# A change to a kernel

A Trainium2 kernel in raw Bass. Each change is traced through the code before it is run; then its result is given, and at the end why.

## The inputs

The reference program's inputs, by name, type and shape:

~~~text
x: float32 [3125, 256]
src: int32 [100000]
dst: int32 [100000]
L0_gnn_w_in: float32 [256, 256]
L0_gnn_b_in: float32 [256]
L0_gnn_ln1_g: float32 [2, 256]
L0_gnn_ln1_b: float32 [2, 256]
L0_gnn_ln2_g: float32 [2, 256]
L0_gnn_ln2_b: float32 [2, 256]
L0_gnn_wq: float32 [2, 256, 256]
L0_gnn_bq: float32 [2, 256]
L0_gnn_wk: float32 [2, 256, 256]
L0_gnn_bk: float32 [2, 256]
L0_gnn_wv: float32 [2, 256, 256]
L0_gnn_bv: float32 [2, 256]
L0_gnn_wo: float32 [2, 256, 256]
L0_gnn_bo: float32 [2, 256]
L0_gnn_w1: float32 [2, 256, 1024]
L0_gnn_b1: float32 [2, 1024]
L0_gnn_w2: float32 [2, 1024, 256]
L0_gnn_b2: float32 [2, 256]
L0_ffn_Wr: float32 [256, 8]
L0_ffn_br: float32 [8]
L0_ffn_W1: float32 [8, 256, 512]
L0_ffn_b1: float32 [8, 512]
L0_ffn_W2: float32 [8, 512, 256]
L0_ffn_b2: float32 [8, 256]
L0_ffn_gamma: float32 [256]
L0_ffn_beta: float32 [256]
~~~

## The kernel

This version passes the check below. Parts that the changes do not touch are left out, as marked.

~~~python
from contextlib import ExitStack
import concourse.bass as bass
from concourse import mybir
ALU = mybir.AluOpType
ACT = mybir.ActivationFunctionType
AX = mybir.AxisListType
F32 = mybir.dt.float32
BF16 = mybir.dt.bfloat16
I32 = mybir.dt.int32
U32 = mybir.dt.uint32
N, D, E = 3125, 256, 100000
H, DH = 8, 32
LAYERS, FFN = 2, 1024
NEXP, FE, TOPK = 8, 512, 2
EPS = 1e-5
CAPACITY = float(-(-(N * 125) // (NEXP * 100)))
P = 128
TN = 125
NT = N // TN
BT = 5
NBATCH = NT // BT
BLK = 512
NBLK = -(-E // BLK)
CH = BLK // P
VG = 4
NG = -(-(NBLK + NT - 1) // VG)
NG += -(NG - 2) % 3
NV = NG * VG
GC = VG * CH
NC = NV * CH
HV = NV // 2
LB = NBLK // 2
BIG = 1e30
ROW = 2 * D
WOFF = D - 2 * H
WCOL = D + 2 * H
QC = D + H
SLOTS = 3
RING = SLOTS * GC * ROW
STEADY = (NG - 2) // SLOTS
USES = [len(range(s, NG, SLOTS)) for s in range(SLOTS)]
assert STEADY * SLOTS + 2 == NG
def hold(eng, sem, value, passed):
    eng.wait_ge(sem, value)
    eng.sem_inc(passed, 1)
class Steps:
    def __init__(self, sem, base=0):
        self.sem, self.base, self.n = sem, base, 0
    def did(self, ins):
        ins.then_inc(self.sem, 1)
        self.n += 1
        return self.n
    def sync(self, eng, n=None):
        eng.wait_ge(self.sem, self.base + (self.n if n is None else n))
PASSES = {
    "in": ["norm", "turn", "proj", "norm", "turn", "qkv"],
    "mid": ["agg", "turn", "proj", "norm", "turn", "mlp", "norm", "turn", "qkv"],
    "last": ["agg", "turn", "proj", "norm", "turn", "mlp", "norm"],
    "moe": ["take", "turn", "mlp", "norm"],
}
def count(kind, *names):
    return sum(s in names for s in PASSES[kind])
PREP_IND = 17
C_SP, C_ENDS, C_XY, C_DM, C_MU, C_ARG, C_SELF = 1, 5, 8, 10, 18, 21, 23
R_MEAN, R_E1, R_E2, R_E3, R_TOPW, R_WEIGHTS = 1, 4, 17, 38, 41, 46
W_STEPS = {"in": 7, "mid": 10, "last": 3}
H_STEPS = {"in": 5, "mid": 5, "last": 5, "moe": 0}
D_STEPS = {"in": 19, "mid": 24, "last": 16, "moe": 21}
def program(nc, A, out):
    ctx = ExitStack()
    with ctx, nc.allow_non_contiguous_dma(reason="index tables and columns of vectors, once"):
        def sb(name, shape, dt=F32):
            return ctx.enter_context(nc.sbuf_tensor(name, shape, dt))
        def sem(name):
            return ctx.enter_context(nc.semaphore(name))
        def scratch(name, shape, dt=F32):
            return nc.dram_tensor(name, shape, dt, kind="Internal").ap()
# ... lines 78 to 86 left out
        ring = sb("ring", [P, RING])
# ... lines 88 to 102 left out
        ones = sb("ones", [P, P])
# ... lines 104 to 128 left out
        small = sb("small", [P, 64])
# ... lines 130 to 134 left out
        def part(n, p=P):
            nonlocal o
            v = ring[0:p, o:o + n]
            o += n
            return v
        up_T = part(FFN // P * BT * TN).rearrange("p (f n) -> p f n", f=FFN // P)
        kv_b = part(BT * ROW, TN).rearrange("p (j c) -> p j c", j=BT)
        tok = part(BT * D, TN).rearrange("p (j c) -> p j c", j=BT)
        tok_T = part(2 * BT * TN).rearrange("p (a n) -> p a n", a=2)
        qf = part(BT * QC, TN).rearrange("p (j c) -> p j c", j=BT)
        qr = part(BT * QC, TN).rearrange("p (j c) -> p j c", j=BT)
        x_in = part(BT * D, TN).rearrange("p (j c) -> p j c", j=BT)
        h_b = part(BT * D, TN).rearrange("p (j c) -> p j c", j=BT)
        own_v = part(BT * D, TN).rearrange("p (j c) -> p j c", j=BT)
        h_spare = kv_b.rearrange("p j c -> p (j c)")[:, 0:BT * D].rearrange("p (j c) -> p j c", j=BT)
        h_n = {"mid": x_in, "last": h_spare, "moe": h_spare}
        w_qkv = part(2 * 3 * D).rearrange("p (a n) -> p a n", a=2)
        w_sq = part(2 * D).rearrange("p (a n) -> p a n", a=2)
        w_up = part(2 * FFN).rearrange("p (a n) -> p a n", a=2)
        w_down = part(FFN // P * D).rearrange("p (f n) -> p f n", f=FFN // P)
        row_qkv, row_sq, row_down = part(3 * D, 1), part(D, 1), part(D, 1)
        assert o <= RING
        o = 0
        e_i = part(2 * 2 * BLK, HV).rearrange("p (a m e) -> p a m e", a=2, m=2)
        e_src = part(2 * BLK, HV).rearrange("p (m e) -> p m e", m=2)
        e_dst = part(2 * BLK, HV).rearrange("p (m e) -> p m e", m=2)
        e_val = part(2 * BLK, HV).rearrange("p (m e) -> p m e", m=2)
        e_key = part(2 * BLK, HV).rearrange("p (m e) -> p m e", m=2)
        e_dl = part(2 * BLK, HV).rearrange("p (m e) -> p m e", m=2)
        e_prev = part(2 * BLK, HV).rearrange("p (m e) -> p m e", m=2)
# ... lines 165 to 176 left out
        bank = [ctx.enter_context(nc.psum_tensor(f"bank{i}", [P, 512], F32)) for i in range(8)]
# ... lines 178 to 184 left out
        S = {n: sem(n) for n in (
# ... lines 186 to 189 left out
            "ch_dve", "ch_pe", "ch_act", "ix_staged", "w_ready", "d_ready", "agg", "agg_used", "edge_step", "route",
            "route_dma", "route_pe", "route_act", "chosen")}
        gath = [[sem(f"gath{g}{q}") for q in range(VG)] for g in range(SLOTS)]
        PS = {k: {n: sem(f"{n}_{k}") for n in (
            "x_in", "x_late", "out_free", "head", "stat", "rs_ready", "rs_step", "dve", "tok", "turned", "evac", "mm", "bank_free", "up", "gelu", "kvc", "done")}
            for k in PASSES}
        CH_DVE, CH_PE, CH_ACT = 23, 5, 4
        W_TOTAL = {"in": 10, "mid": 26, "last": 34}
        PASS_NO = {"in": 0, "mid": 1, "last": 2, "moe": 3}
        b2_rows = x_in[0:1, 0:TOPK, :]
        MLP_CUT = ((0, 3 * TN), (3 * TN, 2 * TN))
        def tiles_of(engine, visit, n):
            _, t = nc.values_load_multi_w_load_instructions(
                t_row[0:1, bass.ds(visit, n)], engines=[engine], min_val=0, max_val=NT - 1,
                skip_runtime_bounds_check_because="t_row is a count cut off at NT - 1")
            return t
        def in_slots(eng, group, begun=False):
            if not begun:
                for k in range(SLOTS):
                    group(k, k, True)
            with eng.Fori(1, STEADY) as i:
                for u in range(SLOTS):
                    group(i * SLOTS + u, u, False)
            for k in (NG - 2, NG - 1):
                group(k, k % SLOTS, False)
        def in_steps(eng, step):
            def fixed(k):
                step(k, k % SLOTS, lambda j: (k + j) // SLOTS, k == 0, min(NG - 1 - k, 2))
            fixed(0)
            with eng.Fori(0, STEADY - 1) as i:
                for u in range(1, SLOTS + 1):
                    step(i * SLOTS + u, u % SLOTS, lambda j, u=u: i + (u + j) // SLOTS, False, 2)
            for k in range(NG - 1 - SLOTS, NG):
                fixed(k)
        block = ctx.enter_context(nc.Block())
        vec, ten, sca, gps, syn = nc.vector, nc.tensor, nc.scalar, nc.gpsimd, nc.sync
        @block.sync
        def _(sp):
# ... lines 228 to 236 left out
            for rows, col, pad in ((src_rows, o_load, fill_0), (dst_rows, o_load2, fill_m1)):
                line = rows.rearrange("b e -> (b e)")
                sp.dma_start(line[0:E].rearrange("(p c) -> p c", p=TN), col.bitcast(I32)).then_inc(S["edges_copied"], 16)
                n, k = (NBLK + 1) * BLK - E, BLK
                for at, k in ((E, n - BLK), (E + n - BLK, BLK)):
# ... lines 242 to 244 left out
            sp.dma_start(key_line[:, 1:1 + NC * P].rearrange(by_visit, m=2, p=HV), e_key).then_inc(S["lines_out"], 16)
            sp.dma_start(key_line[:, 0:1], small[0:1, 10:11]).then_inc(S["lines_out"], 16)
            sp.dma_start(key_line[:, NC * P + 1:NC * P + 2], small[0:1, 10:11]).then_inc(S["lines_out"], 16)
            sp.dma_start(dl_line.rearrange(by_visit, m=2, p=HV), b_dl).then_inc(S["lines_out"], 16)
            sp.wait_ge(S["lines_out"], 64)
# ... lines 250 to 258 left out
            sp.dma_start(pen_b.rearrange(by_visit, m=2, p=HV), b_pb).then_inc(S["lines_out"], 16)
            sp.dma_start(pen_f[:, NC * P:NC * P + P], b_pf[0:1, 0, 0:P]).then_inc(S["lines_out"], 16)
            sp.wait_ge(S["lines_out"], 64 + 48)
            for hh in range(H):
                sp.dma_start(kp[hh:hh + 1, :], pen_f.rearrange("a (c e) -> (a e) c", e=P)[0:1, :]).then_inc(S["lines_in"], 16)
            def load_w(kind, layer):
                todo = []
                if kind == "in":
                    todo += [(w_sq[:, :, :], A["L0_gnn_w_in"].rearrange("(a p) n -> p a n", p=P)),
                             (row_sq[:, :], A["L0_gnn_b_in"].rearrange("(a n) -> a n", a=1))]
                else:
                    todo += [(w_sq[:, :, :], A["L0_gnn_wo"][layer].rearrange("(a p) n -> p a n", p=P)),
                             (row_sq[:, :], A["L0_gnn_bo"][layer:layer + 1, :]),
                             (w_up[:, :, :], A["L0_gnn_w1"][layer].rearrange("(a p) n -> p a n", p=P)),
                             (up_bias[:, :], A["L0_gnn_b1"][layer].rearrange("(f p) -> p f", p=P)),
                             (w_down[:, :, :], A["L0_gnn_w2"][layer].rearrange("(f p) n -> p f n", p=P)),
                             (row_down[:, :], A["L0_gnn_b2"][layer:layer + 1, :]),
                             (g_col[:, 2, :], A["L0_gnn_ln2_g"][layer].rearrange("(a p) -> p a", p=P)),
                             (g_col[:, 3, :], A["L0_gnn_ln2_b"][layer].rearrange("(a p) -> p a", p=P))]
                if kind in ("in", "mid"):
                    nl = 0 if kind == "in" else layer + 1
                    for i, n in enumerate("qkv"):
                        todo += [(w_qkv[:, :, i * D:(i + 1) * D], A[f"L0_gnn_w{n}"][nl].rearrange("(a p) n -> p a n", p=P)),
                                 (row_qkv[:, i * D:(i + 1) * D], A[f"L0_gnn_b{n}"][nl:nl + 1, :])]
                    todo += [(g_col[:, 0, :], A["L0_gnn_ln1_g"][nl].rearrange("(a p) -> p a", p=P)),
                             (g_col[:, 1, :], A["L0_gnn_ln1_b"][nl].rearrange("(a p) -> p a", p=P))]
                for o_, i_ in todo:
                    sp.dma_start(o_, i_).then_inc(S["w_in_dma"], 16)
            def dense(kind):
                s, no = PS[kind], PASS_NO[kind]
                n_tok, n_used = count(kind, "turn") * BT, count(kind, "proj", "mlp") * BT
                def rows(t, it, c0=0, c1=None):
                    return t.rearrange("(t p) c -> p t c", p=TN)[:, bass.ds(it * BT, BT), c0:c1]
                def load_x(it):
                    sp.dma_start(x_in[:, :, :], rows(A["x"], it)).then_inc(s["x_late" if kind == "last" else "x_in"], 16)
                def load_h(it):
                    sp.dma_start(h_n[kind][:, :, :], rows(h_dram, it)).then_inc(s["x_in"], 16)
                def load_v(it):
                    sp.dma_start(own_v[:, :, :], rows(kv_in, it, D, ROW)).then_inc(s["x_in"], 16)
                def batch(it, last):
                    if not last:
                        if kind == "in":
                            hold(sp, s["tok"], it * n_tok + BT, S["sp_passed"])
                            load_x(it + 1)
                        if kind in ("mid", "last"):
                            hold(sp, s["tok"], it * n_tok + BT, S["sp_passed"])
                            load_v(it + 1)
                            hold(sp, s["bank_free"], it * n_used + BT + 3, S["sp_passed"])
                            load_h(it + 1)
                        if kind == "last":
                            hold(sp, s["stat"], it * (2 * BT) + 2 * BT, S["sp_passed"])
                            load_x(it + 1)
                    if kind in ("in", "mid"):
                        for j in range(BT):
                            hold(sp, s["kvc"], it * BT + j + 1, S["sp_passed"])
                            sp.dma_start(kv_out.rearrange("(t p) c -> p t c", p=TN)[:, bass.ds(it * BT + j, 1), :],
                                         kv_b[:, j:j + 1, :]).then_inc(S["kv_out"], 16)
                    hold(sp, s["done"], it + 1, S["sp_passed"])
                    if kind == "moe":
                        sp.dma_start(rows(out, it), h_b[:, :, :]).then_inc(S["out_done"], 16)
                        if not last:
                            load_h(it + 1)
                        hold(sp, S["out_done"], it * 16 + 16, s["out_free"])
                    else:
                        sp.dma_start(rows(h_dram, it), h_b[:, :, :]).then_inc(S["h_out"], 16)
                        if kind in ("in", "mid"):
                            hold(sp, S["kv_out"], it * (BT * 16) + (no * NBATCH + 1) * BT * 16, S["sp_passed"])
                        hold(sp, S["h_out"], it * 16 + (no * NBATCH + 1) * 16, s["out_free"])
                sp.sem_inc(s["out_free"], 1)
                if kind in ("mid", "last"):
                    load_v(0)
                if kind != "in":
                    load_h(0)
                if kind in ("in", "last"):
                    load_x(0)
                if kind in ("in", "mid"):
                    tables(no, True)
                with sp.Fori(0, NBATCH - 1) as it:
                    batch(it, False)
                batch(NBATCH - 1, True)
            def tables(layer, begin):
                def group(k, slot, first):
                    if not first:
                        hold(sp, S["agg"], k * VG + (layer * NV - (SLOTS - 1) * VG), S["sp_passed"])
                    t = S[f"tab{slot}"]
                    for hh in range(H):
                        sp.dma_start(pens[hh * GC:(hh + 1) * GC, slot, :, :],
                                     pen_lines[:, bass.ds(k * (GC * P), GC * P)].rearrange("a (c e) -> c a e", e=P)).then_inc(t, 16)
                    sp.dma_start(dt[:, slot, :], dl_line[:, bass.ds(k * (GC * P), GC * P)].to_broadcast([TN, GC * P])).then_inc(t, 16)
                if begin:
                    for k in range(SLOTS):
# ... lines 350 to 363 left out
            sp.wait_ge(S["pass_over"], 2)
            tables(1, False)
            sp.wait_ge(S["edges_over"], 2)
            load_w("last", 1)
            dense("last")
            sp.wait_ge(S["pass_over"], 3)
            r = S["route_dma"]
            sp.dma_start(w_qkv[:, 0, 0:2 * NEXP].rearrange("p (a n) -> p a n", a=2), A["L0_ffn_Wr"].rearrange("(a p) n -> p a n", p=P)).then_inc(r, 16)
            sp.dma_start(row_qkv[:, 0:NEXP], A["L0_ffn_br"].rearrange("(a n) -> a n", a=1)).then_inc(r, 16)
            sp.dma_start(row_qkv[:, D:2 * D], A["L0_ffn_gamma"].rearrange("(a n) -> a n", a=1)).then_inc(r, 16)
            sp.dma_start(row_qkv[:, 2 * D:3 * D], A["L0_ffn_beta"].rearrange("(a n) -> a n", a=1)).then_inc(r, 16)
            sp.wait_ge(S["chosen"], 1)
            f = FE // P
            for i in range(TOPK):
                ex = sp.value_load(exp_ix[0:1, i:i + 1], min_val=0, max_val=NEXP - 1)
                sp.dma_start(w_up[:, :, i * FE:(i + 1) * FE], A["L0_ffn_W1"].rearrange("x (a p) n -> p (x a) n", p=P)[:, bass.ds(ex * 2, 2), :]).then_inc(r, 16)
                sp.dma_start(up_bias[:, i * f:(i + 1) * f], A["L0_ffn_b1"].rearrange("x (f p) -> p (x f)", p=P)[:, bass.ds(ex * f, f)]).then_inc(r, 16)
                sp.dma_start(w_down[:, i * f:(i + 1) * f, :], A["L0_ffn_W2"].rearrange("x (f p) n -> p (x f) n", p=P)[:, bass.ds(ex * f, f), :]).then_inc(r, 16)
                sp.dma_start(b2_rows[:, i, :], A["L0_ffn_b2"][bass.ds(ex, 1), :]).then_inc(r, 16)
            dense("moe")
        @block.gpsimd
        def _(pool):
            c = S["pool_const"]
            gps.iota(iota_f[:, :], pattern=[[1, P]], base=0, channel_multiplier=0, allow_small_or_imprecise_dtypes=True).then_inc(c, 1)
            gps.iota(iota_p[:, :], pattern=[[0, 1]], base=0, channel_multiplier=1, allow_small_or_imprecise_dtypes=True).then_inc(c, 1)
            gps.iota(iota_v, pattern=[[1, NV]], base=0, channel_multiplier=0, allow_small_or_imprecise_dtypes=True).then_inc(c, 1)
            gps.memset(ident[:, :], 0.0).then_inc(c, 1)
            pool.wait_ge(c, 4)
            gps.affine_select(out=ident[:, :], in_=ident[:, :], compare_op=ALU.not_equal, fill=1.0, base=0,
                              pattern=[[-1, P]], channel_multiplier=1).then_inc(c, 1)
            pool.wait_ge(S["blocks"], 1)
            pool.wait_ge(S["edges_copied"], 96)
            for a, rows in enumerate((src_rows, dst_rows)):
                for m in range(2):
                    gps.indirect_dma_start(out=e_i[:, a, m, :].bitcast(I32), out_offset=None, in_=rows,
                                           in_offset=bass.IndirectOffsetOnAxis(ap=small[0:HV, 12 + m:13 + m].bitcast(U32), axis=0)).then_inc(S["rows_in"], 16)
            def dense(kind):
                s, n_norm = PS[kind], count(kind, "norm")
                with pool.Fori(0, NBATCH) as it:
                    for k in range(n_norm):
                        hold(pool, s["stat"], it * (n_norm * BT) + (k + 1) * BT, S["pool_passed"])
                        gps.tensor_scalar(rs[:, :], mv[:, :, 1], EPS, 1.0, ALU.add, ALU.mult).then_inc(s["rs_step"], 1)
                        hold(pool, s["rs_step"], it * n_norm + k + 1, S["pool_passed"])
                        gps.tensor_tensor(rs[:, :], rs[:, :], half[0:TN, :], ALU.pow).then_inc(s["rs_ready"], 1)
            def gathers(layer):
                def group(k, slot, first):
                    if not first:
                        hold(pool, S["agg"], k * VG + (layer * NV - (SLOTS - 1) * VG - VG + 1), S["pool_passed"])
                    gps.tensor_copy(stage_ix[:, slot, :], src_ix[:, bass.ds(k * GC, GC)]).then_inc(S["ix_staged"], 1)
                    hold(pool, S["ix_staged"], k + (layer * NG + 1), S["pool_passed"])
                    for cc in range(GC):
                        if cc and cc % CH == 0 and not first:
                            hold(pool, S["agg"], k * VG + (layer * NV - SLOTS * VG + cc // CH + 1), S["pool_passed"])
                        gps.indirect_dma_start(out=chunk[:, slot, cc, :], out_offset=None, in_=table,
                                               in_offset=bass.IndirectOffsetOnAxis(ap=stage_ix[:, slot, cc:cc + 1], axis=0)).then_inc(gath[slot][cc // CH], 16)
                in_slots(pool, group)
            dense("in")
            pool.wait_ge(S["kv_out"], NT * 16)
            pool.wait_ge(S["pass_over"], 1)
            pool.wait_ge(S["h_out"], NBATCH * 16)
            table = kv_table
            gathers(0)
            dense("mid")
            pool.wait_ge(S["kv_out"], 2 * NT * 16)
            pool.wait_ge(S["pass_over"], 2)
            pool.wait_ge(S["h_out"], 2 * NBATCH * 16)
            table = kv_table2
            gathers(1)
            dense("last")
            dense("moe")
        @block.tensor
        def _(pe):
# ... lines 436 to 448 left out
            mm.then_inc(S["turned_rows"], 1)
            ten.transpose(bank[0][0:H, 256:256 + P], lane_h[:, :], ident[:, :]).then_inc(S["turned_rows"], 1)
            def fold(kind):
                pe.wait_ge(S["w_in_dma"], 16 * W_TOTAL[kind])
# ... lines 453 to 462 left out
            def dense(kind):
                s = PS[kind]
                n_turn, n_mm = count(kind, "turn") * BT, count(kind, "proj", "mlp", "qkv") * BT
                n_used = count(kind, "proj", "mlp") * BT
                n_mlp = FFN // P * 2
                FREE = [2, 3, 3, 4, 5]
                with pe.Fori(0, NBATCH) as it:
                    turn = used = kvc = 0
                    for stage in PASSES[kind]:
                        if stage == "turn":
                            for j in range(BT):
                                pe.wait_ge(s["tok"], it * n_turn + turn + j + 1)
                                if j >= 2:
                                    pe.wait_ge(s["evac"], it * n_turn + turn + j - 1)
                                for a in range(2):
                                    mm = ten.transpose(bank[j % 2][:, a * TN:(a + 1) * TN], tok[:, j, a * P:(a + 1) * P], ident[0:TN, 0:TN])
                                mm.then_inc(s["turned"], 1)
                            turn += BT
                        elif stage == "proj":
                            for j in range(BT):
                                pe.wait_ge(s["evac"], it * n_turn + turn - BT + j + 1)
                                pe.wait_ge(s["bank_free"], it * n_used + used + FREE[j])
                                o_ = bank[4 + j % 3][0:TN, 0:D]
                                ten.matmul(o_, ones[0:1, 0:TN], row_sq[:, :], start=True, stop=False)
                                for a in range(2):
                                    mm = ten.matmul(o_, tok_T[:, a, j * TN:(j + 1) * TN], w_sq[:, a, :], start=False, stop=(a == 1))
                                mm.then_inc(s["mm"], 1)
                            used += BT
                        elif stage == "mlp":
                            pe.wait_ge(s["evac"], it * n_turn + turn)
                            for n in range(n_mlp):
                                f, (c0, cn) = n // 2, MLP_CUT[n % 2]
                                if n >= 4:
                                    pe.wait_ge(s["gelu"], it * n_mlp + n - 3)
                                for a in range(2):
                                    mm = ten.matmul(bank[n % 4][:, 0:cn], w_up[:, a, f * P:(f + 1) * P], tok_T[:, a, c0:c0 + cn], start=(a == 0), stop=(a == 1))
                                mm.then_inc(s["up"], 1)
                            pe.wait_ge(s["gelu"], it * n_mlp + n_mlp)
                            for j in range(BT):
                                pe.wait_ge(s["bank_free"], it * n_used + used + FREE[j])
                                o_ = bank[4 + j % 3][0:TN, 0:D]
                                ten.matmul(o_, ones[0:1, 0:TN], row_down[:, :], start=True, stop=False)
                                for f in range(FFN // P):
                                    mm = ten.matmul(o_, up_T[:, f, j * TN:(j + 1) * TN], w_down[:, f, :], start=False, stop=(f == FFN // P - 1))
                                mm.then_inc(s["mm"], 1)
                            used += BT
                        elif stage == "qkv":
                            for j in range(BT):
                                pe.wait_ge(s["evac"], it * n_turn + turn - BT + j + 1)
                                if j >= 2:
                                    pe.wait_ge(s["kvc"], it * BT + j - 1)
                                for c0, c1, b in ((0, 512, bank[4 + 2 * (j % 2)]), (512, 768, bank[5 + 2 * (j % 2)])):
                                    ten.matmul(b[0:TN, 0:c1 - c0], ones[0:1, 0:TN], row_qkv[:, c0:c1], start=True, stop=False)
                                    for a in range(2):
                                        mm = ten.matmul(b[0:TN, 0:c1 - c0], tok_T[:, a, j * TN:(j + 1) * TN], w_qkv[:, a, c0:c1], start=False, stop=(a == 1))
                                mm.then_inc(s["mm"], 1)
            def edges(layer):
                def queries(k, slot, t, pairs, first=False):
                    gk = k + layer * NG
                    if 0 in pairs:
# ... lines 523 to 535 left out
                def turn_hot(k, slot, v, first):
                    if not (first and v == 0):
                        pe.wait_ge(S["hot_copied"], k * VG + (layer * NV + v))
                    for c4 in range(CH):
                        cc = v * CH + c4
                        mm = ten.transpose(hot_T[:, c4, 0:TN], dt[:, slot, cc * P:(cc + 1) * P], ident_b[0:TN, 0:TN])
                    mm.then_inc(S["hot_turned"], 1)
                def maxima(k, n):
                    pe.wait_ge(S["ch_dve"], (k + layer * NG) * CH_DVE + {1: C_SP, 2: C_ENDS, 3: C_XY}[n])
                    if n == 1:
                        mm = ten.transpose(b_ch[:, 0:P], sp_e[:, :, :].rearrange("p h c -> p (h c)"), ident[:, :])
                    elif n == 2:
                        mm = ten.matmul(b_ch[0:H, 128:160], lane_h[:, :], ends[:, :, :].rearrange("p a c -> p (a c)"), start=True, stop=True)
                    else:
                        mm = ten.matmul(b_ch[:, 160:192], lane_hT[:, :], flows, start=True, stop=True)
                    mm.then_inc(S["ch_pe"], 1)
                def sums(k, slot, v, first=False):
                    gk = k + layer * NG
                    pe.wait_ge(S["hot_copied"], gk * VG + v + 1)
                    pe.wait_ge(S["w_ready"], gk * VG + v + 1)
                    if not (first and v < 2):
                        pe.wait_ge(S["agg_used"], gk * VG + v - 1)
                    for c4 in range(CH):
                        cc = v * CH + c4
                        mm = ten.matmul(b_acc[v % 2][0:TN, 0:WCOL], dhot[:, cc, :], chunk[:, slot, cc, WOFF:ROW], start=(c4 == 0), stop=(c4 == CH - 1))
                    mm.then_inc(S["agg"], 1)
                def step(k, slot, turn, first, left):
# ... lines 563 to 569 left out
                    def ahead(b):
                        if left:
                            queries(k + 1, (slot + 1) % SLOTS, t1, (b,))
                    turn_hot(k, slot, 0, first)
                    ahead(2)
                    pe.wait_ge(S["ch_dve"], gk * CH_DVE + C_MU)
                    ten.matmul(b_ch[0:TN, 192:192 + H], delta[:, :], r_diag[:, :], start=True, stop=True).then_inc(S["ch_pe"], 1)
                    ten.transpose(b_ch[:, 256:256 + P], f_lane[:, :], ident[:, :]).then_inc(S["ch_pe"], 1)
                    turn_hot(k, slot, 1, False)
                    ahead(3)
# ... lines 580 to 629 left out
            mm.then_inc(S["route_pe"], 1)
            ten.matmul(bank[7][0:TN, :], ones[0:1, 0:TN], row_qkv[:, D:3 * D], start=True, stop=True).then_inc(S["route_pe"], 1)
            pe.wait_ge(S["route"], R_TOPW)
            ten.matmul(bank[2][:, 0:TOPK], ones[0:1, :], small[0:1, 62:64], start=True, stop=True).then_inc(S["route_pe"], 1)
            pe.wait_ge(S["route"], R_WEIGHTS)
            dense("moe")
        @block.scalar
        def _(act):
            def dense(kind):
                s = PS[kind]
                n_turn, n_mm = count(kind, "turn") * BT, count(kind, "proj", "mlp", "qkv") * BT
                n_mlp = FFN // P * 2
                with act.Fori(0, NBATCH) as it:
                    turn = mm = 0
                    for stage in PASSES[kind]:
                        if stage == "turn":
                            for j in range(BT):
                                act.wait_ge(s["turned"], it * n_turn + turn + j + 1)
                                sca.activation(tok_T[:, :, j * TN:(j + 1) * TN], bank[j % 2][:, 0:2 * TN].rearrange("p (a n) -> p a n", a=2), ACT.Copy).then_inc(s["evac"], 1)
                            turn += BT
                        elif stage == "mlp":
                            for n in range(n_mlp):
                                f, (c0, cn) = n // 2, MLP_CUT[n % 2]
                                act.wait_ge(s["up"], it * n_mlp + n + 1)
                                sca.activation(up_T[:, f, c0:c0 + cn], bank[n % 4][:, 0:cn], ACT.Gelu, bias=up_bias[:, f:f + 1]).then_inc(s["gelu"], 1)
                        elif stage == "qkv":
                            act.wait_ge(s["out_free"], it + 1)
                            for j in range(BT):
                                act.wait_ge(s["mm"], it * n_mm + mm + j + 1)
                                b0, b1 = bank[4 + 2 * (j % 2)], bank[5 + 2 * (j % 2)]
                                sca.activation(qf[:, j, 0:D], b0[0:TN, 0:D], ACT.Copy)
                                sca.activation(kv_b[:, j, 0:D], b0[0:TN, D:2 * D], ACT.Copy)
                                sca.activation(kv_b[:, j, D:ROW].rearrange("p (d h) -> p h d", h=H),
                                               b1[0:TN, 0:D].rearrange("p (h d) -> p h d", h=H), ACT.Copy).then_inc(s["kvc"], 1)
                        if stage in ("proj", "mlp"):
                            mm += BT
            def edges(layer):
                def copy_self(k, slot):
                    act.wait_ge(S["q_ready"], (k + layer * NG) * (GC // 2) + GC // 2)
                    sca.activation(ss_e[:, slot, :, :].rearrange("p h c -> p c h"), b_ss[:, 0:P].rearrange("p (c h) -> p c h", h=H), ACT.Copy).then_inc(S["ss_copied"], 1)
                def step(k, slot, turn, first, left):
                    gk = k + layer * NG
                    def copy_hot(v):
                        act.wait_ge(S["hot_turned"], gk * VG + v + 1)
                        sca.activation(dhot[:, v * CH:(v + 1) * CH, :], hot_T[:, :, 0:TN], ACT.Copy).then_inc(S["hot_copied"], 1)
# ... lines 675 to 688 left out
                    if left == 2:
                        nn = (slot + 2) % SLOTS
                        act.wait_ge(S[f"tab{nn}"], turn(2) * ((H + 1) * 16) + (layer * USES[nn] + 1) * (H + 1) * 16)
                        sca.activation(dt[:, nn, :], dt[:, nn, :], ACT.Abs, bias=minus_p[0:TN, :]).then_inc(S["dl_abs"], 1)
                        act.wait_ge(S["dl_abs"], k + (layer * (NG - 2) + 1))
                        sca.activation(dt[:, nn, :], dt[:, nn, :], ACT.Relu, bias=ones[0:TN, 0:1], scale=-1.0).then_inc(S["onehot"], 1)
                    if left:
                        copy_self(k + 1, (slot + 1) % SLOTS)
# ... lines 697 to 703 left out
            for n, (at, i_, w, b_) in enumerate(((R_E1, 8, NEXP, 58), (R_E2, 16, NEXP, 58), (R_E3, 60, TOPK, 58))):
                act.wait_ge(S["route"], at)
                sca.activation(small[0:1, i_:i_ + w], small[0:1, i_:i_ + w], ACT.Exp, bias=small[0:1, b_:b_ + 1]).then_inc(S["route_act"], 1)
            dense("moe")
        @block.vector
        def _(v):
            tt, ts = vec.tensor_tensor, vec.tensor_scalar
            vec.memset(fill_m1.bitcast(I32), -1).then_inc(S["pads"], 1)
            vec.memset(fill_0.bitcast(I32), 0).then_inc(S["pads"], 1)
            vec.memset(small[0:1, 10:11], -2.0).then_inc(S["pads"], 1)
            st = Steps(S["prep"])
            def do(ins):
                st.did(ins)
                st.sync(v)
# ... lines 718 to 738 left out
            do(vec.tensor_copy(small[0:HV, 16:18], bank[1][0:HV, 0:2]))
            vec.tensor_copy(small[0:HV, 12:14].bitcast(U32), small[0:HV, 16:18]).then_inc(S["blocks"], 1)
            for m in range(2):
                do(ts(small[0:HV, 18 + m:19 + m], small[0:HV, 16 + m:17 + m], iota_p[0:HV, :], -1.0, ALU.subtract, ALU.mult))
# ... lines 743 to 805 left out
            def dense(kind):
# ... lines 807 to 809 left out
                n_norm = count(kind, "norm")
                n_x = {"in": 16, "mid": 32, "last": 32, "moe": 16}[kind]
                def tiles_of_batch(it):
                    return acc[:, bass.ds(it * (BT * WCOL), BT * WCOL)].rearrange("p (j w) -> p j w", j=BT)
                def norm(it, no, src, dst, ready, st):
                    for j in range(BT):
# ... lines 816 to 818 left out
                        vec.bn_aggr(mv[:, j, :], stat[:, j, :]).then_inc(s["stat"], 1)
                    v.wait_ge(s["stat"], it * (n_norm * BT) + (no + 1) * BT)
                    v.wait_ge(s["rs_ready"], it * n_norm + no + 1)
                    for j in range(BT):
                        ins = ts(dst[:, j, 0:D], src[:, j, :], mv[:, j, 0:1], rs[:, j:j + 1], ALU.subtract, ALU.mult)
                        if ready is None:
                            st.did(ins)
                        else:
                            ins.then_inc(ready, 1)
                def head(it):
                    st = Steps(s["head"], it * H_STEPS[kind])
                    if kind != "moe":
                        v.wait_ge(s["x_in"], it * n_x + n_x)
                    tiles = tiles_of_batch(it)
                    if kind == "in":
                        norm(it, 0, x_in, tok, s["tok"], st)
                    elif kind == "moe":
                        for j in range(BT):
                            vec.tensor_copy(tok[:, j, :], tiles[:, j, 0:D]).then_inc(s["tok"], 1)
                    else:
                        z, own = tiles[:, :, 0:H], tiles[:, :, H:2 * H]
                        val = tiles[:, :, 2 * H:WCOL].rearrange("p j (d h) -> p j d h", h=H)
                        den = small[0:TN, 0:BT * H].rearrange("p (j h) -> p j h", h=H)
                        mine = own_v.rearrange("p j (d h) -> p j d h", h=H)
                        st.did(tt(den, z, own, ALU.add)); st.sync(v)
                        st.did(ts(den, den, 1e-30, None, ALU.max)); st.sync(v)
                        st.did(vec.reciprocal(den, den))
                        st.did(tt(mine, mine, own.rearrange("p j (a h) -> p j a h", a=1).to_broadcast([TN, BT, DH, H]), ALU.mult)); st.sync(v)
                        st.did(tt(mine, mine, val, ALU.add)); st.sync(v)
                        for j in range(BT):
                            tt(tok[:, j, :].rearrange("p (h d) -> p d h", h=H), own_v[:, j, :].rearrange("p (d h) -> p d h", h=H),
                               den[:, j:j + 1, :].to_broadcast([TN, DH, H]), ALU.mult).then_inc(s["tok"], 1)
                    assert st.n == H_STEPS[kind], (kind, st.n)
                def batch(it, last):
                    st = Steps(s["dve"], it * D_STEPS[kind])
                    mm = used = 0
                    norms, turns = int(kind == "in"), 1
                    tiles = tiles_of_batch(it)
                    stages = PASSES[kind][1:]
                    def next_head():
                        if not last:
                            v.wait_ge(s["evac"], it * n_tok + n_tok)
                            head(it + 1)
                    v.wait_ge(s["out_free"], it + 1)
                    if kind == "moe":
                        next_head()
                    for k, stage in enumerate(stages):
                        if stage in ("proj", "mlp"):
                            for j in range(BT):
                                v.wait_ge(s["mm"], it * n_mm + mm + j + 1)
                                r = bank[4 + j % 3][0:TN, 0:D]
                                if kind == "in":
                                    ins = vec.tensor_copy(h_b[:, j, :], r)
                                elif kind == "moe":
                                    ins = tt(tiles[:, j, 0:D], tiles[:, j, 0:D], r, ALU.add)
                                elif stage == "proj":
                                    ins = tt(h_b[:, j, :], h_n[kind][:, j, :], r, ALU.add)
                                else:
                                    ins = tt(h_b[:, j, :], h_b[:, j, :], r, ALU.add)
                                ins.then_inc(s["bank_free"], 1)
                            mm += BT
                            used += BT
                            hold(v, s["bank_free"], it * n_used + used + 3, S["dve_passed"])
                            if kind == "last" and stage == "mlp":
                                v.wait_ge(s["x_late"], it * 16 + 16)
                                st.did(tt(h_b[:, :, :], h_b[:, :, :], x_in[:, :, :], ALU.add)); st.sync(v)
                        elif stage == "norm":
                            feeds = k + 1 < len(stages)
                            src = tiles[:, :, 0:D] if kind == "moe" else h_b
                            dst = tok if feeds else h_b if kind == "moe" else tiles
                            norm(it, norms, src, dst, s["tok"] if feeds else None, st)
                            norms += 1
                            if feeds:
                                turns += 1
                                if turns == n_tok // BT:
                                    next_head()
                            else:
                                st.sync(v)
                        elif stage == "qkv":
                            for j in range(BT):
                                v.wait_ge(s["kvc"], it * BT + j + 1)
                                st.did(tt(qr[:, j, 0:D], qf[:, j, 0:D], kv_b[:, j, 0:D], ALU.mult)); st.sync(v)
                                st.did(vec.tensor_reduce(qf[:, j, D:QC], qr[:, j, 0:D].rearrange("p (h d) -> p h d", h=H), AX.X, ALU.add))
                            st.sync(v)
                            q3 = qs[:, bass.ds(it * (BT * 3 * QC), BT * 3 * QC)].rearrange("p (j r c) -> p j r c", j=BT, r=3)
                            st.did(vec.tensor_copy(q3[:, :, 0, :], qf)); st.sync(v)
                            st.did(tt(qr, qf, q3[:, :, 0, :], ALU.subtract)); st.sync(v)
                            st.did(vec.tensor_copy(q3[:, :, 1, :], qr)); st.sync(v)
                            st.did(tt(q3[:, :, 2, :], qr, q3[:, :, 1, :], ALU.subtract)); st.sync(v)
                    if kind == "moe":
                        v.wait_ge(s["x_in"], it * n_x + n_x)
                        gain, shift = bank[7][0:TN, 0:D], bank[7][0:TN, D:2 * D]
                        for x, op in ((gain, ALU.mult), (shift, ALU.add)):
# ... lines 912 to 923 left out
            def edges(layer):
                es = Steps(S["edge_step"], layer * 2)
                def onehot(k, slot, turn):
                    v.wait_ge(S[f"tab{slot}"], turn * ((H + 1) * 16) + (layer * USES[slot] + 1) * (H + 1) * 16)
                    ts(dt[:, slot, :], dt[:, slot, :], iota_p[0:TN, :], None, ALU.is_equal).then_inc(S["onehot"], 1)
# ... lines 929 to 940 left out
                def pe(k, n):
                    v.wait_ge(S["ch_pe"], (k + layer * NG) * CH_PE + n)
                def scores_max(k, slot, st):
                    v.wait_ge(S["score"], (k + layer * NG) * VG + VG)
                    v.wait_ge(S["ss_copied"], k + (layer * NG + 1))
                    st.did(tt(sp_e[:, :, :], s_e[:, slot, :, :], ss_e[:, slot, :, :], ALU.max))
                    assert st.n == C_SP
                def in_chunks(k, slot, st):
                    pf, pb, sT = pens[:, slot, 0, :], pens[:, slot, 1, :], b_ch[:, 0:P]
                    pe(k, 1)
                    st.did(vec.tensor_tensor_scan(f_lane[:, 1:P], pf[:, 1:P], sT[:, 1:P], sT[:, 0:1], ALU.add, ALU.max))
                    st.did(vec.tensor_tensor_scan(b_lane[:, ::-1][:, 1:P], pb[:, ::-1][:, 1:P], sT[:, ::-1][:, 1:P], sT[:, P - 1:P], ALU.add, ALU.max))
                    st.sync(v)
                    st.did(ts(ends[:, 0, :], lane_c[:, 0, :], f_lane[:, P - 1:P], None, ALU.mult))
                    st.did(ts(ends[:, 1, :], lane_c[:, 0, :], b_lane[:, 0:1], None, ALU.mult))
                    assert st.n == C_ENDS
                    st.did(vec.tensor_copy(g_run[:, 0:1], g_run[:, GC:GC + 1]))
# ... lines 958 to 969 left out
                def step(k, slot, turn, first, left):
# ... lines 971 to 974 left out
                    head = Steps(S["ch_dve"], (gk + 1) * CH_DVE)
                    def do(ins):
                        st.did(ins)
                        st.sync(v)
                    def ahead(b):
                        if left:
                            scores(k + 1, nxt, turn(1), b)
                    def weigh(q):
                        val = chunk[:, slot, q * CH:(q + 1) * CH, D:ROW].rearrange("p c (d h) -> p c d h", h=H)
                        w = b_p[:, q * CH * H:(q + 1) * CH * H].rearrange("p (c a h) -> p c a h", c=CH, a=1).to_broadcast([P, CH, DH, H])
                        tt(val, val, w, ALU.mult).then_inc(S["w_ready"], 1)
                    def add(q, t):
                        v.wait_ge(S["agg"], gk * VG + q + 1)
                        if q == 0:
                            st.sync(v)
                        else:
                            v.wait_ge(S["agg_used"], gk * VG + q)
                        at = acc[:, bass.ds(t[max(q, 0)] * WCOL, WCOL)]
                        tt(at, at, b_acc[q % 2][0:TN, 0:WCOL], ALU.add).then_inc(S["agg_used"], 1)
# ... lines 994 to 1069 left out
            st = Steps(S["route"])
            def col(c, n=NEXP):
                return small[0:1, c:c + n]
            def softmax_top(x, e_no, n=NEXP):
                do(vec.tensor_reduce(col(58, 1), col(x, n), AX.X, ALU.max))
                do(ts(col(58, 1), col(58, 1), -1.0, None, ALU.mult))
                assert st.n == (R_E1, R_E2, R_E3)[e_no], (e_no, st.n)
                v.wait_ge(S["route_act"], e_no + 1)
                do(vec.tensor_reduce(col(59, 1), col(x, n), AX.X, ALU.add))
                do(vec.reciprocal(col(59, 1), col(59, 1)))
# ... lines 1080 to 1096 left out
            for i in range(TOPK):
                do(vec.tensor_reduce(col(60 + i, 1), col(16), AX.X, ALU.max))
                do(ts(col(24), col(16), col(60 + i, 1), None, ALU.is_equal))
                do(ts(col(32), col(24), -99.0, 99.0, ALU.mult, ALU.add))
                do(tt(col(24), col(24), iota_f[0:1, 0:NEXP], ALU.mult))
                do(tt(col(32), col(32), col(24), ALU.add))
                do(vec.tensor_reduce(col(40 + i, 1), col(32), AX.X, ALU.min))
                do(ts(col(24), iota_f[0:1, 0:NEXP], col(40 + i, 1), -10.0, ALU.is_equal, ALU.mult))
                do(tt(col(16), col(16), col(24), ALU.add))
            vec.tensor_copy(exp_ix[:, :], col(40, TOPK)).then_inc(S["chosen"], 1)
            softmax_top(60, 2, TOPK)
            do(ts(col(62, TOPK), col(60, TOPK), col(59, 1), None, ALU.mult))
            assert st.n == R_TOPW, st.n
            v.wait_ge(S["route_pe"], 4)
            do(vec.tensor_copy(small[:, 4:6], bank[2][:, 0:TOPK]))
            v.wait_ge(S["route_dma"], 16 * (4 + 4 * TOPK))
            f = FE // P
            for i in range(TOPK):
                st.did(ts(w_down[:, i * f:(i + 1) * f, :], w_down[:, i * f:(i + 1) * f, :], small[:, 4 + i:5 + i], None, ALU.mult))
            do(ts(row_down[:, :], b2_rows[:, 0, :], col(4, 1), None, ALU.mult))
            do(vec.scalar_tensor_tensor(out=row_down[:, :], in0=b2_rows[:, 1, :], scalar=col(5, 1), in1=row_down[:, :], op0=ALU.mult, op1=ALU.add))
            assert st.n == R_WEIGHTS, st.n
            dense("moe")
_INS = ["x", "src", "dst"] + [f"L0_gnn_{n}" for n in (
    "w_in", "b_in", "ln1_g", "ln1_b", "ln2_g", "ln2_b", "wq", "bq", "wk", "bk", "wv", "bv", "wo", "bo", "w1", "b1", "w2", "b2")] + [
    f"L0_ffn_{n}" for n in ("Wr", "br", "W1", "b1", "W2", "b2", "gamma", "beta")]
def kernel(**inputs):
    import numpy as _np
    import concourse.bacc as _bacc
    from concourse import mybir as _mybir
    from concourse.bass_utils import run_bass_kernel_spmd as _run
    nc = _bacc.Bacc("TRN2", target_bir_lowering=False, num_devices=1)
    arrays, args = {}, {}
    for name in _INS:
        a = _np.ascontiguousarray(inputs[name])
        arrays[f"in_{name}_dram"] = a
        args[name] = nc.dram_tensor(f"in_{name}_dram", a.shape, _mybir.dt.from_np(a.dtype), kind="ExternalInput").ap()
    out = nc.dram_tensor("out_0_dram", (N, D), _mybir.dt.float32, kind="ExternalOutput").ap()
# ... lines 1135 to 1138 left out
~~~

## The check

Each version is built for the chip and then run in the instruction-level simulator with its race detector on. The run must end, and the outputs must be finite and agree with the reference within bounds. A version can fail by a data race, a semaphore race, a deadlock, NaN or inf, wrong values, a read of memory that it has not written, or a refusal by the build. The simulator fills memory that was never written with NaN and refuses most reads of bytes that still belong to an earlier tile.

## Change 1, to the kernel above

~~~diff
--- before.py
+++ after.py
@@ -64,8 +64,8 @@
 C_SP, C_ENDS, C_XY, C_DM, C_MU, C_ARG, C_SELF = 1, 5, 8, 10, 18, 21, 23
 R_MEAN, R_E1, R_E2, R_E3, R_TOPW, R_WEIGHTS = 1, 4, 17, 38, 41, 46
 W_STEPS = {"in": 7, "mid": 10, "last": 3}
-H_STEPS = {"in": 5, "mid": 5, "last": 5, "moe": 0}
-D_STEPS = {"in": 19, "mid": 24, "last": 16, "moe": 21}
+H_STEPS = {"in": 5, "mid": 6, "last": 6, "moe": 1}
+D_STEPS = {"in": 19, "mid": 25, "last": 17, "moe": 21}
 def program(nc, A, out):
     ctx = ExitStack()
     with ctx, nc.allow_non_contiguous_dma(reason="index tables and columns of vectors, once"):
@@ -152,7 +152,8 @@
         w_sq = part(2 * D).rearrange("p (a n) -> p a n", a=2)
         w_up = part(2 * FFN).rearrange("p (a n) -> p a n", a=2)
         w_down = part(FFN // P * D).rearrange("p (f n) -> p f n", f=FFN // P)
-        row_qkv, row_sq, row_down = part(3 * D, 1), part(D, 1), part(D, 1)
+        row_qkv = part(3 * D, 1)
+        bias_sq, bias_down = part(D, TN), part(D, TN)
         assert o <= RING
         o = 0
         e_i = part(2 * 2 * BLK, HV).rearrange("p (a m e) -> p a m e", a=2, m=2)
@@ -196,7 +197,7 @@
         CH_DVE, CH_PE, CH_ACT = 23, 5, 4
         W_TOTAL = {"in": 10, "mid": 26, "last": 34}
         PASS_NO = {"in": 0, "mid": 1, "last": 2, "moe": 3}
-        b2_rows = x_in[0:1, 0:TOPK, :]
+        b2_rows = x_in[:, 0:TOPK, :]
         MLP_CUT = ((0, 3 * TN), (3 * TN, 2 * TN))
         def tiles_of(engine, visit, n):
             _, t = nc.values_load_multi_w_load_instructions(
@@ -265,14 +266,14 @@
                 todo = []
                 if kind == "in":
                     todo += [(w_sq[:, :, :], A["L0_gnn_w_in"].rearrange("(a p) n -> p a n", p=P)),
-                             (row_sq[:, :], A["L0_gnn_b_in"].rearrange("(a n) -> a n", a=1))]
+                             (bias_sq[:, :], A["L0_gnn_b_in"].rearrange("(a n) -> a n", a=1).to_broadcast([TN, D]))]
                 else:
                     todo += [(w_sq[:, :, :], A["L0_gnn_wo"][layer].rearrange("(a p) n -> p a n", p=P)),
-                             (row_sq[:, :], A["L0_gnn_bo"][layer:layer + 1, :]),
+                             (bias_sq[:, :], A["L0_gnn_bo"][layer:layer + 1, :].to_broadcast([TN, D])),
                              (w_up[:, :, :], A["L0_gnn_w1"][layer].rearrange("(a p) n -> p a n", p=P)),
                              (up_bias[:, :], A["L0_gnn_b1"][layer].rearrange("(f p) -> p f", p=P)),
                              (w_down[:, :, :], A["L0_gnn_w2"][layer].rearrange("(f p) n -> p f n", p=P)),
-                             (row_down[:, :], A["L0_gnn_b2"][layer:layer + 1, :]),
+                             (bias_down[:, :], A["L0_gnn_b2"][layer:layer + 1, :].to_broadcast([TN, D])),
                              (g_col[:, 2, :], A["L0_gnn_ln2_g"][layer].rearrange("(a p) -> p a", p=P)),
                              (g_col[:, 3, :], A["L0_gnn_ln2_b"][layer].rearrange("(a p) -> p a", p=P))]
                 if kind in ("in", "mid"):
@@ -379,7 +380,7 @@
                 sp.dma_start(w_up[:, :, i * FE:(i + 1) * FE], A["L0_ffn_W1"].rearrange("x (a p) n -> p (x a) n", p=P)[:, bass.ds(ex * 2, 2), :]).then_inc(r, 16)
                 sp.dma_start(up_bias[:, i * f:(i + 1) * f], A["L0_ffn_b1"].rearrange("x (f p) -> p (x f)", p=P)[:, bass.ds(ex * f, f)]).then_inc(r, 16)
                 sp.dma_start(w_down[:, i * f:(i + 1) * f, :], A["L0_ffn_W2"].rearrange("x (f p) n -> p (x f) n", p=P)[:, bass.ds(ex * f, f), :]).then_inc(r, 16)
-                sp.dma_start(b2_rows[:, i, :], A["L0_ffn_b2"][bass.ds(ex, 1), :]).then_inc(r, 16)
+                sp.dma_start(b2_rows[:, i, :], A["L0_ffn_b2"][bass.ds(ex, 1), :].to_broadcast([TN, D])).then_inc(r, 16)
             dense("moe")
         @block.gpsimd
         def _(pool):
@@ -483,9 +484,8 @@
                                 pe.wait_ge(s["evac"], it * n_turn + turn - BT + j + 1)
                                 pe.wait_ge(s["bank_free"], it * n_used + used + FREE[j])
                                 o_ = bank[4 + j % 3][0:TN, 0:D]
-                                ten.matmul(o_, ones[0:1, 0:TN], row_sq[:, :], start=True, stop=False)
                                 for a in range(2):
-                                    mm = ten.matmul(o_, tok_T[:, a, j * TN:(j + 1) * TN], w_sq[:, a, :], start=False, stop=(a == 1))
+                                    mm = ten.matmul(o_, tok_T[:, a, j * TN:(j + 1) * TN], w_sq[:, a, :], start=(a == 0), stop=(a == 1))
                                 mm.then_inc(s["mm"], 1)
                             used += BT
                         elif stage == "mlp":
@@ -501,9 +501,8 @@
                             for j in range(BT):
                                 pe.wait_ge(s["bank_free"], it * n_used + used + FREE[j])
                                 o_ = bank[4 + j % 3][0:TN, 0:D]
-                                ten.matmul(o_, ones[0:1, 0:TN], row_down[:, :], start=True, stop=False)
                                 for f in range(FFN // P):
-                                    mm = ten.matmul(o_, up_T[:, f, j * TN:(j + 1) * TN], w_down[:, f, :], start=False, stop=(f == FFN // P - 1))
+                                    mm = ten.matmul(o_, up_T[:, f, j * TN:(j + 1) * TN], w_down[:, f, :], start=(f == 0), stop=(f == FFN // P - 1))
                                 mm.then_inc(s["mm"], 1)
                             used += BT
                         elif stage == "qkv":
@@ -825,6 +824,8 @@
                             st.did(ins)
                         else:
                             ins.then_inc(ready, 1)
+                def bias(t, b):
+                    return tt(t, t, b.rearrange("p (a c) -> p a c", a=1).to_broadcast([TN, BT, D]), ALU.add)
                 def head(it):
                     st = Steps(s["head"], it * H_STEPS[kind])
                     if kind != "moe":
@@ -835,6 +836,7 @@
                     elif kind == "moe":
                         for j in range(BT):
                             vec.tensor_copy(tok[:, j, :], tiles[:, j, 0:D]).then_inc(s["tok"], 1)
+                        st.did(bias(tiles[:, :, 0:D], bias_down))
                     else:
                         z, own = tiles[:, :, 0:H], tiles[:, :, H:2 * H]
                         val = tiles[:, :, 2 * H:WCOL].rearrange("p j (d h) -> p j d h", h=H)
@@ -848,6 +850,7 @@
                         for j in range(BT):
                             tt(tok[:, j, :].rearrange("p (h d) -> p d h", h=H), own_v[:, j, :].rearrange("p (d h) -> p d h", h=H),
                                den[:, j:j + 1, :].to_broadcast([TN, DH, H]), ALU.mult).then_inc(s["tok"], 1)
+                        st.did(bias(h_n[kind], bias_sq))
                     assert st.n == H_STEPS[kind], (kind, st.n)
                 def batch(it, last):
                     st = Steps(s["dve"], it * D_STEPS[kind])
@@ -864,11 +867,13 @@
                         next_head()
                     for k, stage in enumerate(stages):
                         if stage in ("proj", "mlp"):
+                            if k == 1 and kind != "in":
+                                v.wait_ge(s["head"], it * H_STEPS[kind] + H_STEPS[kind])
                             for j in range(BT):
                                 v.wait_ge(s["mm"], it * n_mm + mm + j + 1)
                                 r = bank[4 + j % 3][0:TN, 0:D]
                                 if kind == "in":
-                                    ins = vec.tensor_copy(h_b[:, j, :], r)
+                                    ins = tt(h_b[:, j, :], r, bias_sq, ALU.add)
                                 elif kind == "moe":
                                     ins = tt(tiles[:, j, 0:D], tiles[:, j, 0:D], r, ALU.add)
                                 elif stage == "proj":
@@ -890,6 +895,8 @@
                             norms += 1
                             if feeds:
                                 turns += 1
+                                if "mlp" in stages[k:]:
+                                    st.did(bias(h_b, bias_down)); st.sync(v)
                                 if turns == n_tok // BT:
                                     next_head()
                             else:
@@ -1113,8 +1120,8 @@
             f = FE // P
             for i in range(TOPK):
                 st.did(ts(w_down[:, i * f:(i + 1) * f, :], w_down[:, i * f:(i + 1) * f, :], small[:, 4 + i:5 + i], None, ALU.mult))
-            do(ts(row_down[:, :], b2_rows[:, 0, :], col(4, 1), None, ALU.mult))
-            do(vec.scalar_tensor_tensor(out=row_down[:, :], in0=b2_rows[:, 1, :], scalar=col(5, 1), in1=row_down[:, :], op0=ALU.mult, op1=ALU.add))
+            do(ts(bias_down[:, :], b2_rows[:, 0, :], small[0:TN, 4:5], None, ALU.mult))
+            do(vec.scalar_tensor_tensor(out=bias_down[:, :], in0=b2_rows[:, 1, :], scalar=small[0:TN, 5:6], in1=bias_down[:, :], op0=ALU.mult, op1=ALU.add))
             assert st.n == R_WEIGHTS, st.n
             dense("moe")
 _INS = ["x", "src", "dst"] + [f"L0_gnn_{n}" for n in (
~~~

### Trace

1. Hunks in order.
- Counts: `H_STEPS` mid/last 6, moe 1; `D_STEPS` mid 25, last 17.
- Ring: one-partition `row_sq`, `row_down` become `bias_sq`, `bias_down` on TN = 125 partitions.
- `b2_rows` becomes `x_in[:, 0:TOPK, :]`.
- `load_w`: three bias DMAs get a `to_broadcast([TN, D])` source, semaphore `w_in_dma`.
- Route: the `b2_rows` DMA gets a broadcast source, semaphore `route_dma`.
- PE proj and mlp-down: bias matmul removed, `start` moves to the first data matmul, banks 4 to 6.
- DVE: new `bias`, an in-place add.
- DVE `head`, moe: `bias(tiles[:, :, 0:D], bias_down)` after the five copies into `tok`.
- DVE `head`, mid/last: `bias(h_n[kind], bias_sq)`.
- DVE `batch`: a wait on `s["head"]` at `k == 1`; the "in" copy becomes an add.
- DVE norm stage: `bias(h_b, bias_down)` with `st.sync`.
- Route weights: `bias_down` formed on 125 partitions with `small[0:TN, 4:5]` and `small[0:TN, 5:6]`.

2. Space and writers. `part` advances `o` by `n` whatever `p` is, so the sum 3D + D + D is unchanged and `assert o <= RING` holds. The DMA count is unchanged, so `W_TOTAL` and `16 * (4 + 4 * TOPK)` still fit. The broadcast DMAs write all 125 partitions of `bias_sq`, `bias_down` and `b2_rows`. `small[:, 4:6]` is written on all partitions by `do(vec.tensor_copy(small[:, 4:6], bank[2][:, 0:TOPK]))`, and `do` waits for it. The operand `r` is the only PSUM input of the new "in" add, which is legal for VectorE.

3. PSUM groups. Is every group still opened? `start=(a == 0)` and `start=(f == 0)` open each one. The removed matmuls carried no wait and no increment; the `bank_free` and `evac` waits stay above them.

4. Counts. In mid, `stages` = turn, proj, norm, turn, mlp, norm, turn, qkv. The norm at k = 2 has "mlp" ahead and gets one bias; the norm at k = 5 does not: 24 + 1 = 25. In last, k = 2 gets it and k = 5 has `feeds` false: 17. "in" has no mlp: 19. In moe, `stages` = turn, mlp, norm and the norm does not feed: 21. `head` adds one step in mid, last and moe: 6, 6, 1. All asserts agree.

5. The new `head` wait. `k == 1` is proj in mid/last and mlp in moe. Mid needs 6, 12, ..., 30 for it = 0, 1, ..., 4, which is the bias of `head(it)` complete. In moe it needs it + 1. `next_head()` issues `head(it + 1)` first, so the count may reach it + 2; both increments come from VectorE, whose queue the Trainium skill, "PSUM — Partial Sum Buffer", states to be strict FIFO. The read-after-write on `h_n` and `tiles` is closed, and no wait is unreachable.

6. `bias(h_n[kind], bias_sq)` against DMA. `head` opens with `v.wait_ge(s["x_in"], it * n_x + n_x)`, 32 per batch, covering `load_v` and `load_h`. The next `load_h(it + 1)` is held by `bank_free` ≥ it·10 + 8, the five proj adds, which follow the wait of step 5. In last, `h_n` is `h_spare` inside `kv_b`, and no `kv_out` store runs in that pass. In last, `next_head` comes at k = 2 and waits for `load_h(it + 1)`, which needs only `tok` and the proj adds, both earlier. This access is ordered.

7. `bias(h_b, bias_down)` against the norm just before it. With `feeds` true, `norm` issues five `ts(dst[:, j, 0:D], src[:, j, :], ...)` that read `h_b` and increment `s["tok"]`. The next VectorE instruction is `tt(h_b, h_b, bias_down, add)`, which writes `h_b`. Does a wait stand between them? `turns += 1` is Python only; `st.sync(v)` comes after the bias, not before. No wait on `tok` or `evac` precedes it. So the write follows five reads of the same bytes with program order on one engine as the only link.

8. The same shape in moe. `vec.tensor_copy(tok[:, j, :], tiles[:, j, 0:D]).then_inc(s["tok"], 1)` for j = 0 to 4 reads `tiles`; `bias(tiles[:, :, 0:D], bias_down)` writes those bytes at once, again without a wait. Tile 4 is read by the instruction directly in front of the write.

9. Is a same-engine write-after-read ordered? The Trainium skill, "VectorE: DVE Perf Modes", states that an op normally starts only when the pipe has emptied, that an op which is not held starts earlier, and that the drain is no data-visibility fence. Its measured failures are read-after-write; for write-after-read the Trainium skill does not say. Here the bias and the `ts` start in quadrant 0 for inputs and output, so by that model the bias is not held and may overlap the last `ts`. The queue is in order, and the bias streams j = 0 first, reaching tile 4 only after 1024 elements, while the `ts` on tile 4 reads 256. The values are therefore right in practice, but no semaphore orders the pair.

10. How does the printed code treat such pairs? In `head`, `st.did(vec.reciprocal(den, den))` is followed without sync only by an op on `mine`, a different buffer. In qkv, iteration j writes `qr[:, j]`, distinct from what the previous reduce read. `tt(qr, qf, ...)` overwrites `qr` after `st.sync(v)`. In `in_chunks`, `ends` is written after `st.sync(v)`. `tok` is rewritten by `next_head` only after `v.wait_ge(s["evac"], it * n_tok + n_tok)`. In every printed place an overwrite has a wait that covers the earlier readers, directly or through PE and ACT. Before the change, the first overwrite of `h_b` after the norm was the mlp add behind `v.wait_ge(s["mm"], ...)`, which follows `tok`, `turned`, `evac`, `up`, `gelu`. The new bias is the first write without such a chain.

11. VectorE reads of the bias against the weight DMA. Formerly only PE read these rows. In "in", the add waits on `mm`, behind PE's `fold` wait on `w_in_dma`. In mid, `head(0)` reads `bias_sq` after `x_in` only, as far as the printed lines show. The lines that start `dense` and fold the weights on VectorE (743 to 805, 807 to 809, 912 to 923, 994 to 1069) are left out, so this is not decided. In moe, `bias_down` is written under `do`, before `dense("moe")`.

12. Values. Mid: h + bo + proj, then norm, then + b2, then + mlp, as before, provided the norm reads `h_b` before the bias. Moe: `tok` takes the tile before the bias. The sums match the old ones up to rounding.

13. Forecast. Build, counts, space, PSUM flags and values hold. The first printed gap is in mid, batch 0: `bias(h_b, bias_down)` writes `h_b` with no wait after the norm's reads; the moe `head` repeats it later. If the race detector counts in-order issue on one engine as order for write-after-read, the version passes. The printed code guards every such overwrite, so a data race at that bias is the likelier outcome.

Verdict before the run: it fails with a data race (chance of passing: 42 in 100).

### Result

The version failed with a data race.

~~~text
RaceCondition: Single-core race (core 0)
WRITE(ring) without proper synchronization with prior op READ(ring) which is DVE instruction #2765, but this WRITE is only synchronized with DVE instructions through #2764.
Prior Instruction I-10995 : DVE TensorScalarPtr wait:S[rs_ready_mid]>=R[DVE_tmp_10992] out=[dt.float32@ring_set+7560:[[24576, 125], [1, 256]]] in=[dt.float32@ring_set+14010:[[24576, 125], [1, 256]], dt.float32@mv_set:[[10, 125], [1, 1]], dt.float32@rs_set:[[5, 125], [1, 1]]] op0=AluOpType.subtract reverse0=False op1=AluOpType.mult reverse1=False apply_transpose=False is_tensor_scalar_addr=False is_scalar_tensor_tensor=False is_tensor_tensor_scan=False negate_second_output=False  update:S[tok_mid]++1
Current Instruction I-11000 : DVE TensorTensor out=[dt.float32@ring_set+14010:[[24576, 125], [1, 1280]]] in=[dt.float32@ring_set+14010:[[24576, 125], [1, 1280]], dt.float32@ring_set+23738:[[24576, 125], [0, 5], [1, 256]]] op=AluOpType.add  update:S[dve_mid]++1
~~~

## Trying a fix

Step 7 found it: DVE #2765 is the `ts` with j = 0, reading `h_b` at 14010 and writing `tok` at 7560; I-11000 is `bias(h_b, bias_down)`. Both this overwrite and step 8's moe twin need a wait on `s["tok"]` covering all five reads.

~~~diff
--- before.py
+++ after.py
@@ -837,4 +837,5 @@
                         for j in range(BT):
                             vec.tensor_copy(tok[:, j, :], tiles[:, j, 0:D]).then_inc(s["tok"], 1)
+                        v.wait_ge(s["tok"], it * n_tok + BT)
                         st.did(bias(tiles[:, :, 0:D], bias_down))
                     else:
@@ -897,4 +898,5 @@
                                 turns += 1
                                 if "mlp" in stages[k:]:
+                                    v.wait_ge(s["tok"], it * n_tok + turns * BT)
                                     st.did(bias(h_b, bias_down)); st.sync(v)
                                 if turns == n_tok // BT:
~~~

After `turns += 1`, `it * n_tok + turns * BT` counts the fifth read of `h_b`; in moe, `it * n_tok + BT` counts the fifth copy. VectorE has already issued those increments, so neither wait deadlocks, and step counts stay unchanged. Hidden risks remain: `bias_sq` against its weight DMA rests on left-out waits, and the moe `head` wait follows a later increment, though from the same engine. Passing is likely. Chance of passing: 80 in 100.

The patched version passed the check.

The pass confirms that the race at `bias(h_b, bias_down)` is gone. The patch cures it: each wait counts all five reads before the write. It gives up any overlap of the add with those reads. The moe hunk was not run alone, so its need is not proven; `n_tok` stands on left-out VectorE lines. The patched version was not run on a chip.

## Why change 1 failed

The rule, which the failing run bears out, is that for the race detector program order on VectorE does not order a write after an earlier read of the same bytes: a semaphore wait or an explicit drain must cover the read. In the passing kernel the first overwrite of `h_b` after the norm's reads was the mlp add behind `v.wait_ge(s["mm"], ...)`, which lies downstream of `tok`.

The trace in hindsight. Step 7 decided it; step 13 placed the first race in mid. One clause of step 11 is too wide: "Formerly only PE read these rows" misses that the kernel's VectorE already read `row_down` in the route, as `in1=row_down[:, :]`; this did not bear on the verdict. The result settles the doubt of steps 9 and 13: the detector does not count in-order issue on VectorE as order for a write after a read. It names tile 0, the first read, where step 9 weighed tile 4. "The values are therefore right in practice" is an inference and was not run. The failing run stopped before the moe `head` bias of step 8; the patched version has a wait on `s["tok"]` there too. Step 11 left the bias reads against the weight DMA open on left-out lines; the patched version passes in the simulator without a change there.

To carry over. When a change inserts a VectorE write behind VectorE reads of the same bytes in raw Bass, check that a semaphore wait covering those reads, or an explicit drain, stands before the write; a sync placed after the write does not satisfy the race detector.
